# A change to a kernel

A Trainium2 kernel in raw Bass. Each change is traced through the code before it is run; then its result is given, and at the end why.

## The kernel

This version passes the check below. Parts that the changes do not touch are left out, as marked.

~~~python
from contextlib import ExitStack
import concourse.bass as bass
from concourse import mybir
ALU = mybir.AluOpType
ACT = mybir.ActivationFunctionType
F32 = mybir.dt.float32
BF16 = mybir.dt.bfloat16
FP8 = mybir.dt.float8e4
U8 = mybir.dt.uint8
P = 128
N = 1024
F = 128
NT = N // P
HALF = 512
BLK = 5
PAT = 1 << BLK
NBLK = -(-P // BLK)
PADDED = NBLK * BLK
PARTS = 3
CODE = PARTS * PAT
NO_EDGE = -1.0e10
D1 = 64
PAIRS = P // 2
QUADS = 4
GROUPS = PAIRS // QUADS
RSLOTS = 4
NO_ATT = -1.0e22
EPS = 1e-5
def wait_apart(eng, sem, value, ready):
    eng.wait_ge(sem, value)
    eng.sem_inc(ready, 1)
EXP_AT, PROBS_AT, ATTEND_AT = 6, 10, 13
TABLES_AT = (16, 20)
ROW_MAX_AT = 4
SCORES_FROM = 6
TABLE_AT = 4
def hidden_place(t, c):
    return (2 * (t * QUADS + c) + 1) * NBLK // (2 * PAIRS)
def score_place(t, h):
    return max(SCORES_FROM + t, hidden_place(t, QUADS - 1) + 3 + h)
SCORES = [(t, h) for t in range(GROUPS) for h in range(2)]
# ... lines 42 to 53 left out
PRE = 3
UNITS = NBLK + 3
ALONE = PRE + UNITS * NT + 2
RING = (UNITS + 1) * NT + 2
LOOKS = NBLK * NT
BESIDE = LOOKS + NT
SPLIT = [(0, 16), (16, NBLK)]
TILE_GROUPS = NT * GROUPS
SLOTS = 3
LAG = 2
HOTS = 4
AFTER_TABLES = NBLK - 1 - TABLES_AT[1] + 1
# ... lines 66 to 114 left out
    slot = (start + at) % SLOTS
# ... lines 116 to 146 left out
def graph_layers_0_1(nc, B, x, adj, w1, w2, a_col, code_w, pat_bias, at_d, x2_d):
    with ExitStack() as ctx:
        def sb(name, shape, dt=F32):
            return ctx.enter_context(nc.sbuf_tensor(name, shape, dt))
        def sem(name):
            return ctx.enter_context(nc.semaphore(name))
        def psum(name):
            return ctx.enter_context(nc.psum_tensor(name, [P, N], F32))
# ... lines 155 to 170 left out
        ident = sb("ident0", [P, P])
# ... lines 172 to 176 left out
        stats = sb("stats", [P, 2, NT, 6])
        mv = sb("mv", [P, 2, NT, 2])
        rstd = sb("rstd", [P, 2, NT])
        power = sb("power", [P, NT])
# ... lines 181 to 198 left out
        adj_loaded, x_loaded, x_kept = sem("adj_loaded"), sem("x_loaded"), sem("x_kept")
# ... lines 200 to 276 left out
            def load_adj(half, b, it):
                pool.dma_start(adj_sb[:, bass.ds(half * NT + it, 1), :],
                               adj[bass.ds(b, 1), bass.ds(it * P, P), :].rearrange("o p j -> p o j")
                               ).then_inc(adj_loaded, 16)
# ... lines 281 to 292 left out
            def rsqrt(i, n):
                wait_apart(pool, norm_aggr[i], n + 1, pool_passed)
                pool.tensor_scalar(rstd[:, i, :], mv[:, i, :, 1], EPS, None, ALU.add).then_inc(norm_eps[i], 1)
                wait_apart(pool, norm_eps[i], n + 1, pool_passed)
                pool.tensor_tensor(rstd[:, i, :], rstd[:, i, :], power[:, :], ALU.pow).then_inc(norm_rstd[i], 1)
# ... lines 298 to 405 left out
            def copy_turned(b0, b1, it, known, pos):
                if known >= 2:
                    act.wait_ge(look_full, att_number(b0, b1, it - 1, known - 1) + 1)
                act.wait_ge(unit_full, before(b0, b1, it, known) + (pos + 1))
                ring = ring_of(known, b0, b1, "probs")
                act.activation(prT[:, :, :], ring[:, :].rearrange("p (t i) -> p t i", t=NT),
                               ACT.Copy).then_inc(unit_free, 1)
# ... lines 413 to 621 left out
            def measure(i, n, z):
                for t in range(NT):
                    op = dve.bn_stats(stats[:, i, t, :], z[:, t, :])
                op.then_inc(norm_stats[i], 1)
                wait_apart(dve, norm_stats[i], n + 1, dve_passed)
                for t in range(NT):
                    op = dve.bn_aggr(mv[:, i, t, :], stats[:, i, t, :])
                op.then_inc(norm_aggr[i], 1)
            def normalise(i, n, z, dst):
                dve.wait_ge(norm_rstd[i], n + 1)
                for t in range(NT):
                    op = dve.tensor_scalar(dst[:, t, :], z[:, t, :], mv[:, i, t, 0:1], rstd[:, i, t:t + 1],
                                           ALU.subtract, ALU.mult)
                return op
# ... lines 636 to 738 left out
def code_constants():
# ... lines 740 to 748 left out
    return weights.reshape(P, NBLK, CODE), np.tile(1 - bits, PARTS).reshape(CODE, 1)
def graph_layers_2_3(nc, B, adj, at_d, x2_d, W2, b2, g2, be2, W3, b3, g3, be3, out):
    L2, L3 = W2.shape[1], W3.shape[1]
    PAIRED = B // 2
    with ExitStack() as ctx:
        def sb(name, shape, dt=F32):
            return ctx.enter_context(nc.sbuf_tensor(name, shape, dt))
        def sem(name):
            return ctx.enter_context(nc.semaphore(name))
        def sems(name):
            return [sem(f"{name}{q}") for q in range(2)]
        ps_h = ctx.enter_context(nc.psum_tensor("ps_h", [P, 2, N], F32))
        ps_g = ctx.enter_context(nc.psum_tensor("ps_g", [P, 2, N], F32))
        h2 = sb("h2", [P, B, N])
        affine = sb("affine", [P, 2])
        ident = sb("ident1", [P, P])
        power = sb("power1", [P, NT])
        hT = sb("hT", [P, 2, N])
        hw = sb("hw", [P, 2, PARTS, N], BF16)
        rest = sb("rest", [P, 2, N])
        x2_in = sb("x2_in", [P, 2, N])
        w2_sb = sb("w2_all", [P, L2, F])
        w3_sb = sb("w3_all", [P, L3, F])
        b2_sb, g2_sb, be2_sb = sb("b2_sb", [P, L2]), sb("g2_sb", [P, L2]), sb("be2_sb", [P, L2])
        b3_sb, g3_sb, be3_sb = (sb(n, [P, L3, F]) for n in ("b3_sb", "g3_sb", "be3_sb"))
        params_loaded = sem("params_loaded")
        ident_zero = sem("ident_zero")
        built = sem("built")
        passed = {e: sem(f"passed_{e}") for e in ("act", "dve", "pool", "pe")}
        affine_done = sem("affine_done")
        layer_2(nc, ctx, locals())
        layer_3(nc, ctx, locals())
def layer_2(nc, outer, v):
    B, L2, PAIRED = v["B"], v["L2"], v["PAIRED"]
    ps_h, ps_g, h2, affine, ident, power = (v[n] for n in ("ps_h", "ps_g", "h2", "affine", "ident", "power"))
    hT, hw, rest, x2_in = (v[n] for n in ("hT", "hw", "rest", "x2_in"))
    w2_sb, w3_sb, b2_sb, g2_sb, be2_sb = (v[n] for n in ("w2_sb", "w3_sb", "b2_sb", "g2_sb", "be2_sb"))
    at_d, x2_d, passed = v["at_d"], v["x2_d"], v["passed"]
    params_loaded, ident_zero, built, affine_done = (v[n] for n in ("params_loaded", "ident_zero", "built", "affine_done"))
    loads = [(w2_sb, v["W2"]), (w3_sb, v["W3"]), (b2_sb, v["b2"]), (g2_sb, v["g2"]), (be2_sb, v["be2"]),
             (v["b3_sb"], v["b3"]), (v["g3_sb"], v["g3"]), (v["be3_sb"], v["be3"])]
    with ExitStack() as ctx:
        def sb(name, shape, dt=F32):
            return ctx.enter_context(nc.sbuf_tensor(name, shape, dt))
        def sem(name):
            return ctx.enter_context(nc.semaphore(name))
        at = sb("at", [P, 2, NT, N], FP8)
        stats = sb("bn_st", [P, 2 * B, 6])
        mv = sb("bn_mv", [P, 2])
        rstd = sb("bn_rstd", [P, 1])
# ... lines 799 to 803 left out
        hin_done, hw_done, high_done = sem("hin_done"), sem("hw_done"), sem("high_done")
        rest_done, mid_done, split_done = sem("rest_done"), sem("mid_done"), sem("split_done")
        sum_done, relu_done = sem("sum_done"), sem("relu_done")
# ... lines 807 to 809 left out
        def pipelined(eng, l, first, ahead, behind):
            ahead(l, first, 0)
            with eng.Fori(0, PAIRED - 1) as i:
                for q in range(2):
                    ahead(l, i * 2 + q + 1, 1 - q)
                    behind(l, i * 2 + q, q)
            ahead(l, B - 1, 1)
            behind(l, B - 2, 0)
            behind(l, B - 1, 1)
# ... lines 819 to 847 left out
        def _(pool):
            pool.memset(ident[:, :], 0.0).then_inc(ident_zero, 1)
            pool.memset(power[:, :], -0.5).then_inc(built, 1)
            pool.wait_ge(ident_zero, 1)
            pool.affine_select(out=ident[:, :], in_=ident[:, :], compare_op=ALU.not_equal, fill=1.0,
                               base=0, pattern=[[-1, P]], channel_multiplier=1).then_inc(built, 1)
            pool.wait_ge(built, 2)
            with pool.Fori(0, L2) as l:
                wait_apart(pool, bn_aggr_done, l + 1, passed["pool"])
                pool.tensor_scalar(rstd[:, :], mv[:, 1:2], EPS, None, ALU.add).then_inc(bn_eps_added, 1)
                wait_apart(pool, bn_eps_added, l + 1, passed["pool"])
                pool.tensor_tensor(rstd[:, :], rstd[:, :], power[:, 0:1], ALU.pow).then_inc(bn_rstd_done, 1)
        @block.tensor
        def _(pe):
            pe.wait_ge(built, 2)
            pe.wait_ge(params_loaded, 16 * len(loads))
            def turn_x2(b, q):
                pe.wait_ge(x2_in_loaded[q], (b - q) * 8 + 16)
                for t in range(NT):
                    mm = pe.transpose(ps_h[:, q, t * P:(t + 1) * P], x2_in[:, q, t * F:(t + 1) * F], ident[:, :])
                mm.then_inc(x2_turned, 1)
            for q in range(2):
                turn_x2(q, q)
            with pe.Fori(1, PAIRED) as i:
                for q in range(2):
                    pe.wait_ge(x2_copied, i * 2 + q - 1)
                    turn_x2(i * 2 + q, q)
            def project(l, b, q):
                pe.wait_ge(hin_done, l * B + b + 1)
                for t in range(NT):
                    mm = pe.matmul(ps_h[:, q, t * P:(t + 1) * P], hT[:, q, t * P:(t + 1) * P],
                                   w2_sb[:, bass.ds(l, 1), :].rearrange("p o f -> p (o f)"),
                                   start=True, stop=True)
                mm.then_inc(hw_done, 1)
            def neighbours(l, b, q):
                wait_apart(pe, split_done, l * B + b + 1, passed["pe"])
                wait_apart(pe, at_loaded[q], l * (8 * B) + (b - q) * 8 + 16, passed["pe"])
                for k in range(NT):
                    for part in range(PARTS):
                        for h in range(2):
                            mm = pe.matmul(ps_g[:, q, h * HALF:(h + 1) * HALF], hw[:, q, part, k * P:(k + 1) * P],
                                           at[:, q, h * NT // 2:(h + 1) * NT // 2, k * P:(k + 1) * P],
                                           start=(k, part) == (0, 0), stop=(k, part) == (NT - 1, PARTS - 1))
                mm.then_inc(sum_done, 1)
            with pe.Fori(0, L2) as l:
                pipelined(pe, l, 0, project, neighbours)
        @block.scalar
        def _(act):
            act.wait_ge(x2_copied, B)
            act.wait_ge(params_loaded, 16 * len(loads))
            def row(b):
                return h2[:, bass.ds(b, 1), :].rearrange("p o n -> p (o n)")
            def enter(l, b, q):
                act.activation(hT[:, q, :], row(b), ACT.Identity, bias=affine[:, 1:2],
                               scale=affine[:, 0:1]).then_inc(hin_done, 1)
                act.wait_ge(hw_done, l * B + b + 1)
                act.activation(hw[:, q, 0, :], ps_h[:, q, :], ACT.Copy).then_inc(high_done, 1)
            def leave(l, b, q):
                wait_apart(act, sum_done, l * B + b + 1, passed["act"])
                act.activation(row(b), ps_g[:, q, :], ACT.Relu, bias=b2_sb[:, bass.ds(l, 1)]
                               ).then_inc(relu_done, 1)
            with act.Fori(0, L2) as l:
                act.wait_ge(affine_done, l + 1)
                pipelined(act, l, 0, enter, leave)
# ... lines 912 to 923 left out
            def split(l, b, q):
                s = l * B + b + 1
                dve.wait_ge(high_done, s)
                dve.tensor_tensor(rest[:, q, :], ps_h[:, q, :], hw[:, q, 0, :], ALU.subtract).then_inc(rest_done, 1)
                dve.wait_ge(rest_done, s)
                dve.tensor_copy(hw[:, q, 1, :], rest[:, q, :]).then_inc(mid_done, 1)
                dve.wait_ge(mid_done, s)
                dve.tensor_tensor(hw[:, q, 2, :], rest[:, q, :], hw[:, q, 1, :], ALU.subtract).then_inc(split_done, 1)
            def measure(l, b, q):
                dve.wait_ge(relu_done, l * B + b + 1)
                for h in range(2):
                    op = dve.bn_stats(stats[:, bass.ds(b * 2 + h, 1), :].rearrange("p o s -> p (o s)"),
                                      h2[:, bass.ds(b, 1), h * HALF:(h + 1) * HALF].rearrange("p o n -> p (o n)"))
                op.then_inc(bn_stats_done, 1)
# ... lines 938 to 948 left out
def layer_3(nc, outer, v):
    B, L2, L3, PAIRED = v["B"], v["L2"], v["L3"], v["PAIRED"]
    ps_h, ps_g, h2, affine, ident, power = (v[n] for n in ("ps_h", "ps_g", "h2", "affine", "ident", "power"))
    hT, hw, rest, x2_in = (v[n] for n in ("hT", "hw", "rest", "x2_in"))
    w3_sb, b3_sb, g3_sb, be3_sb = (v[n] for n in ("w3_sb", "b3_sb", "g3_sb", "be3_sb"))
    adj, x2_d, out, passed = v["adj"], v["x2_d"], v["out"], v["passed"]
    built, affine_done = v["built"], v["affine_done"]
    STAGES = L3 + 2
    with ExitStack() as ctx:
        def sb(name, shape, dt=F32):
            return ctx.enter_context(nc.sbuf_tensor(name, shape, dt))
        def sem(name):
            return ctx.enter_context(nc.semaphore(name))
        def sems(name):
            return [sem(f"l3_{name}{q}") for q in range(2)]
        adj_in = [sb(f"adj_in{q}", [P, NT, N], BF16) for q in range(2)]
        x3 = sb("x3", [P, 2, N])
        h = sb("h", [P, 2, N])
        hb = sb("hb", [P, 2, N])
        z = sb("z3", [P, 2, N])
        res = sb("res", [P, 2, N])
        stats = sb("st3", [P, 2, NT, 6])
        mv = sb("mv3", [P, 2, NT, 2])
        rstd = sb("rstd3", [P, 2, NT])
        adj_loaded, x2_loaded = sems("adj_loaded"), sems("x2_loaded")
        y_done, y_turned = sems("y_done"), sems("y_turned")
        z_done, st_done, mv_done = sems("z_done"), sems("st_done"), sems("mv_done")
        eps_done, rstd_done, norm_done = sems("eps_done"), sems("rstd_done"), sems("norm_done")
        scaled, shifted = sems("scaled"), sems("shifted")
        h_done, h_turned, hT_done = sems("h_done"), sems("h_turned"), sems("hT_done")
        hb_done = sems("hb_done")
        hw_done, high_done = sems("hw_done"), sems("high_done")
        rest_done, mid_done, split_done = sems("rest_done"), sems("mid_done"), sems("split_done")
        sum_done, out_stored = sems("sum_done"), sems("out_stored")
        block = ctx.enter_context(nc.Block())
        def by_node(t):
            return t.rearrange("p (t f) -> p t f", t=NT)
        @block.sync
        def _(sp):
            def load_x2(b, q):
                sp.dma_start(x2_in[:, q, :], x2_d[bass.ds(b, 1), :, :].rearrange("o p n -> p (o n)")
                             ).then_inc(x2_loaded[q], 16)
            for q in range(2):
                load_x2(q, q)
            def pair(i, last):
                if not last:
                    for q in range(2):
                        sp.wait_ge(z_done[q], i * STAGES + 1)
                        load_x2(i * 2 + 2 + q, q)
                for q in range(2):
                    sp.wait_ge(norm_done[q], i * STAGES + STAGES)
                    sp.dma_start(out[bass.ds(i * 2 + q, 1), :, :].rearrange("o (t p) f -> p (o t) f", p=P),
                                 by_node(res[:, q, :])).then_inc(out_stored[q], 16)
            with sp.Fori(0, PAIRED - 1) as i:
                pair(i, False)
            pair(PAIRED - 1, True)
            for q in range(2):
                sp.wait_ge(out_stored[q], 16 * PAIRED)
        @block.gpsimd
        def _(pool):
            def load_adj(b, q):
                pool.dma_start(adj_in[q][:, :, :], adj[bass.ds(b, 1), :, :].rearrange("o (t p) j -> p (o t) j", p=P)
                               ).then_inc(adj_loaded[q], 16)
            def rsqrt(n, q):
                wait_apart(pool, mv_done[q], n + 1, passed["pool"])
                pool.tensor_scalar(rstd[:, q, :], mv[:, q, :, 1], EPS, None, ALU.add).then_inc(eps_done[q], 1)
                wait_apart(pool, eps_done[q], n + 1, passed["pool"])
                pool.tensor_tensor(rstd[:, q, :], rstd[:, q, :], power[:, :], ALU.pow).then_inc(rstd_done[q], 1)
            def add_bias(i, l, q):
                wait_apart(pool, h_done[q], i * (L3 + 1) + l + 1, passed["pool"])
                pool.tensor_tensor(by_node(hb[:, q, :]), by_node(h[:, q, :]),
                                   b3_sb[:, l:l + 1, :].broadcast_to([P, NT, F]), ALU.add).then_inc(hb_done[q], 1)
            for q in range(2):
                load_adj(q, q)
            def pair(i, last):
                for q in range(2):
                    rsqrt(i * STAGES, q)
                for l in range(L3):
                    add_bias(i, l, 0)
                    if l > 0:
                        rsqrt(i * STAGES + l, 1)
                    add_bias(i, l, 1)
                    rsqrt(i * STAGES + 1 + l, 0)
                rsqrt(i * STAGES + L3, 1)
                if not last:
                    for q in range(2):
                        wait_apart(pool, sum_done[q], i * L3 + L3, passed["pool"])
                        load_adj(i * 2 + 2 + q, q)
                for q in range(2):
                    rsqrt(i * STAGES + STAGES - 1, q)
            with pool.Fori(0, PAIRED - 1) as i:
                pair(i, False)
            pair(PAIRED - 1, True)
        @block.tensor
        def _(pe):
            def turn(src, q):
                for t in range(NT):
                    mm = pe.transpose(ps_h[:, q, t * P:(t + 1) * P], src[:, q, t * P:(t + 1) * P], ident[:, :])
                return mm
            def project(i, l, q):
                pe.wait_ge(h_done[q], i * (L3 + 1) + l + 1)
                turn(h, q).then_inc(h_turned[q], 1)
                pe.wait_ge(hT_done[q], i * L3 + l + 1)
                for t in range(NT):
                    mm = pe.matmul(ps_h[:, q, t * P:(t + 1) * P], hT[:, q, t * P:(t + 1) * P], w3_sb[:, l, :],
                                   start=True, stop=True)
                mm.then_inc(hw_done[q], 1)
            def neighbours(i, l, q):
                pe.wait_ge(split_done[q], i * L3 + l + 1)
                if l == 0:
                    pe.wait_ge(adj_loaded[q], i * 16 + 16)
                for j in range(NT):
                    for k in range(NT):
                        for part in range(PARTS):
                            mm = pe.matmul(ps_g[:, q, j * P:(j + 1) * P], adj_in[q][:, k, j * P:(j + 1) * P],
                                           hw[:, q, part, k * P:(k + 1) * P],
                                           start=(k, part) == (0, 0), stop=(k, part) == (NT - 1, PARTS - 1))
                mm.then_inc(sum_done[q], 1)
            with pe.Fori(0, PAIRED) as i:
                for q in range(2):
                    pe.wait_ge(y_done[q], i + 1)
                    turn(hT, q).then_inc(y_turned[q], 1)
                for l in range(L3):
                    for q in range(2):
                        project(i, l, q)
                        neighbours(i, l, q)
        @block.scalar
        def _(act):
            def enter(i, q):
                b = i * 2 + q
                act.activation(hT[:, q, :], h2[:, bass.ds(b, 1), :].rearrange("p o n -> p (o n)"), ACT.Identity,
                               bias=affine[:, 1:2], scale=affine[:, 0:1]).then_inc(y_done[q], 1)
            def keep(i, q):
                act.wait_ge(norm_done[q], i * STAGES + 1)
                act.activation(h[:, q, :], x3[:, q, :], ACT.Copy).then_inc(h_done[q], 1)
            def feed(i, l, q):
                act.wait_ge(h_turned[q], i * L3 + l + 1)
                act.activation(hT[:, q, :], ps_h[:, q, :], ACT.Copy).then_inc(hT_done[q], 1)
                act.wait_ge(hw_done[q], i * L3 + l + 1)
                act.activation(hw[:, q, 0, :], ps_h[:, q, :], ACT.Copy).then_inc(high_done[q], 1)
            def relu(i, l, q):
                act.wait_ge(shifted[q], i * L3 + l + 1)
                act.activation(h[:, q, :], z[:, q, :], ACT.Relu).then_inc(h_done[q], 1)
            with act.Fori(0, PAIRED) as i:
                for q in range(2):
                    enter(i, q)
                for q in range(2):
                    keep(i, q)
                for l in range(L3):
                    feed(i, l, 0)
                    if l > 0:
                        relu(i, l - 1, 1)
                    feed(i, l, 1)
                    relu(i, l, 0)
                relu(i, L3 - 1, 1)
        @block.vector
        def _(dve):
            def normalise(i, n, q, dst):
                s = i * STAGES + n + 1
                dve.wait_ge(z_done[q], s)
                for t in range(NT):
                    op = dve.bn_stats(stats[:, q, t, :], z[:, q, t * F:(t + 1) * F])
                op.then_inc(st_done[q], 1)
                wait_apart(dve, st_done[q], s, passed["dve"])
                for t in range(NT):
                    op = dve.bn_aggr(mv[:, q, t, :], stats[:, q, t, :])
                op.then_inc(mv_done[q], 1)
                dve.wait_ge(rstd_done[q], s)
                for t in range(NT):
                    op = dve.tensor_scalar(dst[:, q, t * F:(t + 1) * F], z[:, q, t * F:(t + 1) * F],
                                           mv[:, q, t, 0:1], rstd[:, q, t:t + 1], ALU.subtract, ALU.mult)
                op.then_inc(norm_done[q], 1)
            def enter(i, q):
                dve.wait_ge(y_turned[q], i + 1)
                dve.wait_ge(x2_loaded[q], i * 16 + 16)
                dve.tensor_tensor(z[:, q, :], ps_h[:, q, :], x2_in[:, q, :], ALU.add).then_inc(z_done[q], 1)
                normalise(i, 0, q, x3)
            def split(i, l, q):
                s = i * L3 + l + 1
                dve.wait_ge(high_done[q], s)
                dve.tensor_tensor(rest[:, q, :], ps_h[:, q, :], hw[:, q, 0, :], ALU.subtract).then_inc(rest_done[q], 1)
                dve.wait_ge(rest_done[q], s)
                dve.tensor_copy(hw[:, q, 1, :], rest[:, q, :]).then_inc(mid_done[q], 1)
                dve.wait_ge(mid_done[q], s)
                dve.tensor_tensor(hw[:, q, 2, :], rest[:, q, :], hw[:, q, 1, :], ALU.subtract
                                  ).then_inc(split_done[q], 1)
            def finish(i, l, q):
                s = i * L3 + l + 1
                dve.wait_ge(hb_done[q], s)
                dve.wait_ge(sum_done[q], s)
                dve.tensor_tensor(z[:, q, :], ps_g[:, q, :], hb[:, q, :], ALU.add).then_inc(z_done[q], 1)
                normalise(i, 1 + l, q, z)
                dve.wait_ge(norm_done[q], i * STAGES + l + 2)
                dve.tensor_tensor(by_node(z[:, q, :]), by_node(z[:, q, :]),
                                  g3_sb[:, l:l + 1, :].broadcast_to([P, NT, F]), ALU.mult).then_inc(scaled[q], 1)
                dve.wait_ge(scaled[q], s)
                dve.tensor_tensor(by_node(z[:, q, :]), by_node(z[:, q, :]),
                                  be3_sb[:, l:l + 1, :].broadcast_to([P, NT, F]), ALU.add).then_inc(shifted[q], 1)
            def leave(i, q):
                dve.wait_ge(h_done[q], i * (L3 + 1) + L3 + 1)
                dve.tensor_tensor(z[:, q, :], h[:, q, :], x3[:, q, :], ALU.add).then_inc(z_done[q], 1)
                normalise(i, STAGES - 1, q, res)
            with dve.Fori(0, PAIRED) as i:
                for q in range(2):
                    enter(i, q)
                for l in range(L3):
                    split(i, l, 0)
                    if l > 0:
                        finish(i, l - 1, 1)
                    split(i, l, 1)
                    finish(i, l, 0)
                finish(i, L3 - 1, 1)
                for q in range(2):
                    leave(i, q)
                for q in range(2):
                    dve.wait_ge(out_stored[q], i * 16 + 16)
def kernel(**inputs):
# ... lines 1166 to 1170 left out
    code, bias = code_constants()
# ... lines 1172 to 1191 left out
    args = [nc.dram_tensor(n, v.shape, mybir.dt.from_np(v.dtype), kind="ExternalInput").ap()
            for n, v in arrays.items()]
    out = nc.dram_tensor("out", arrays["x_in"].shape, F32, kind="ExternalOutput").ap()
    program(nc, *args, out)
    return run_bass_kernel_spmd(nc, [arrays], core_ids=[0]).results[0]["out"]
def program(nc, x, adj, w1, w2, a, code, bias, W2, b2, g2, be2, W3, b3, g3, be3, out):
    B = x.shape[0]
    at_d = nc.dram_tensor("adj_turned", (B * NT, P, N), U8).ap()
    x2_d = nc.dram_tensor("x2_rows", (B, P, N), F32).ap()
# ... lines 1201 to 1203 left out
~~~

## The check

Each version is built for the chip and then run in the instruction-level simulator with its race detector on. The run must end, and the outputs must be finite and agree with the reference within bounds. A version can fail by a data race, a semaphore race, a deadlock, NaN or inf, wrong values, a read of memory that it has not written, or a refusal by the build. The simulator fills memory that was never written with NaN and refuses most reads of bytes that still belong to an earlier tile.

## Change 1, to the kernel above

~~~diff
--- before.py
+++ after.py
@@ -897,9 +897,10 @@
             act.wait_ge(params_loaded, 16 * len(loads))
             def row(b):
                 return h2[:, bass.ds(b, 1), :].rearrange("p o n -> p (o n)")
-            def enter(l, b, q):
+            def enter(b, q):
                 act.activation(hT[:, q, :], row(b), ACT.Identity, bias=affine[:, 1:2],
                                scale=affine[:, 0:1]).then_inc(hin_done, 1)
+            def high(l, b, q):
                 act.wait_ge(hw_done, l * B + b + 1)
                 act.activation(hw[:, q, 0, :], ps_h[:, q, :], ACT.Copy).then_inc(high_done, 1)
             def leave(l, b, q):
@@ -908,7 +909,18 @@
                                ).then_inc(relu_done, 1)
             with act.Fori(0, L2) as l:
                 act.wait_ge(affine_done, l + 1)
-                pipelined(act, l, 0, enter, leave)
+                enter(0, 0)
+                high(l, 0, 0)
+                enter(1, 1)
+                with act.Fori(0, PAIRED - 1) as i:
+                    for q in range(2):
+                        b = i * 2 + q
+                        high(l, b + 1, 1 - q)
+                        enter(b + 2, q)
+                        leave(l, b, q)
+                high(l, B - 1, 1)
+                leave(l, B - 2, 0)
+                leave(l, B - 1, 1)
         @block.vector
         def _(dve):
             dve.wait_ge(params_loaded, 16 * len(loads))
@@ -947,221 +959,309 @@
                 dve.tensor_tensor(affine[:, 1:2], be2_sb[:, bass.ds(l, 1)], prod[:, :], ALU.subtract
                                   ).then_inc(affine_done, 1)
 def layer_3(nc, outer, v):
-    B, L2, L3, PAIRED = v["B"], v["L2"], v["L3"], v["PAIRED"]
+    B, L3 = v["B"], v["L3"]
     ps_h, ps_g, h2, affine, ident, power = (v[n] for n in ("ps_h", "ps_g", "h2", "affine", "ident", "power"))
     hT, hw, rest, x2_in = (v[n] for n in ("hT", "hw", "rest", "x2_in"))
     w3_sb, b3_sb, g3_sb, be3_sb = (v[n] for n in ("w3_sb", "b3_sb", "g3_sb", "be3_sb"))
     adj, x2_d, out, passed = v["adj"], v["x2_d"], v["out"], v["passed"]
-    built, affine_done = v["built"], v["affine_done"]
-    STAGES = L3 + 2
+    IN_FLIGHT = 4
+    ROUNDS = B // IN_FLIGHT
+    STEPS = L3 * IN_FLIGHT
+    ENTER_LAYER = min(1, L3 - 1)
+    assert B % IN_FLIGHT == 0 and L3 >= 2
     with ExitStack() as ctx:
         def sb(name, shape, dt=F32):
             return ctx.enter_context(nc.sbuf_tensor(name, shape, dt))
         def sem(name):
-            return ctx.enter_context(nc.semaphore(name))
-        def sems(name):
-            return [sem(f"l3_{name}{q}") for q in range(2)]
-        adj_in = [sb(f"adj_in{q}", [P, NT, N], BF16) for q in range(2)]
-        x3 = sb("x3", [P, 2, N])
-        h = sb("h", [P, 2, N])
-        hb = sb("hb", [P, 2, N])
-        z = sb("z3", [P, 2, N])
-        res = sb("res", [P, 2, N])
-        stats = sb("st3", [P, 2, NT, 6])
-        mv = sb("mv3", [P, 2, NT, 2])
-        rstd = sb("rstd3", [P, 2, NT])
-        adj_loaded, x2_loaded = sems("adj_loaded"), sems("x2_loaded")
-        y_done, y_turned = sems("y_done"), sems("y_turned")
-        z_done, st_done, mv_done = sems("z_done"), sems("st_done"), sems("mv_done")
-        eps_done, rstd_done, norm_done = sems("eps_done"), sems("rstd_done"), sems("norm_done")
-        scaled, shifted = sems("scaled"), sems("shifted")
-        h_done, h_turned, hT_done = sems("h_done"), sems("h_turned"), sems("hT_done")
-        hb_done = sems("hb_done")
-        hw_done, high_done = sems("hw_done"), sems("high_done")
-        rest_done, mid_done, split_done = sems("rest_done"), sems("mid_done"), sems("split_done")
-        sum_done, out_stored = sems("sum_done"), sems("out_stored")
+            return ctx.enter_context(nc.semaphore("l3_" + name))
+        adj_in = [sb(f"adj_in{q}", [P, NT, N], BF16) for q in range(IN_FLIGHT)]
+        h = sb("h", [P, IN_FLIGHT, N])
+        z = sb("z3", [P, IN_FLIGHT, N])
+        stats = sb("st3", [P, 3, NT, 6])
+        mv = sb("mv3", [P, 3, NT, 2])
+        rstd = sb("rstd3", [P, 3, NT])
+        adj_loaded = [sem(f"adj_loaded{q}") for q in range(IN_FLIGHT)]
+        x2_loaded = [sem(f"x2_loaded{q}") for q in range(2)]
+        out_stored, z_free = sem("out_stored"), sem("z_free")
+        y_done, y_turned, y_added, x3_done = sem("y_done"), sem("y_turned"), sem("y_added"), sem("x3_done")
+        last_h, x3_added, out_done = sem("last_h"), sem("x3_added"), sem("out_done")
+        h_done, h_turned, hT_done, hb_done = sem("h_done"), sem("h_turned"), sem("hT_done"), sem("hb_done")
+        hw_done, high_done, rest_done = sem("hw_done"), sem("high_done"), sem("rest_done")
+        mid_done, split_done = sem("mid_done"), sem("split_done")
+        sum_done, sum_read = sem("sum_done"), sem("sum_read")
+        scaled, shifted, layer_normed = sem("scaled"), sem("shifted"), sem("layer_normed")
+        IN, LAYER, OUT = range(3)
+        summed = [y_added, None, x3_added]
+        normed = [x3_done, layer_normed, out_done]
+        st_done, mv_done, eps_done, rstd_done = ([sem(f"{name}{k}") for k in range(3)]
+                                                 for name in ("st_done", "mv_done", "eps_done", "rstd_done"))
         block = ctx.enter_context(nc.Block())
         def by_node(t):
             return t.rearrange("p (t f) -> p t f", t=NT)
+        def row(b):
+            return h2[:, bass.ds(b, 1), :].rearrange("p o n -> p (o n)")
         @block.sync
         def _(sp):
             def load_x2(b, q):
-                sp.dma_start(x2_in[:, q, :], x2_d[bass.ds(b, 1), :, :].rearrange("o p n -> p (o n)")
-                             ).then_inc(x2_loaded[q], 16)
-            for q in range(2):
+                sp.dma_start(x2_in[:, q % 2, :], x2_d[bass.ds(b, 1), :, :].rearrange("o p n -> p (o n)")
+                             ).then_inc(x2_loaded[q % 2], 16)
+            sp.sem_inc(z_free, IN_FLIGHT)
+            for q in range(IN_FLIGHT):
+                if q >= 2:
+                    sp.wait_ge(x3_done, q - 1)
                 load_x2(q, q)
-            def pair(i, last):
-                if not last:
-                    for q in range(2):
-                        sp.wait_ge(z_done[q], i * STAGES + 1)
-                        load_x2(i * 2 + 2 + q, q)
-                for q in range(2):
-                    sp.wait_ge(norm_done[q], i * STAGES + STAGES)
-                    sp.dma_start(out[bass.ds(i * 2 + q, 1), :, :].rearrange("o (t p) f -> p (o t) f", p=P),
-                                 by_node(res[:, q, :])).then_inc(out_stored[q], 16)
-            with sp.Fori(0, PAIRED - 1) as i:
-                pair(i, False)
-            pair(PAIRED - 1, True)
-            for q in range(2):
-                sp.wait_ge(out_stored[q], 16 * PAIRED)
+            def store(i):
+                for q in range(IN_FLIGHT):
+                    sp.wait_ge(out_done, i * IN_FLIGHT + q + 1)
+                    sp.dma_start(out[bass.ds(i * IN_FLIGHT + q, 1), :, :].rearrange("o (t p) f -> p (o t) f", p=P),
+                                 by_node(z[:, q, :])).then_inc(out_stored, 16)
+                    sp.wait_ge(out_stored, i * (16 * IN_FLIGHT) + 16 * (q + 1))
+                    sp.sem_inc(z_free, 1)
+            with sp.Fori(0, ROUNDS - 1) as i:
+                for q in range(IN_FLIGHT):
+                    sp.wait_ge(x3_done, i * IN_FLIGHT + IN_FLIGHT + q - 1)
+                    load_x2(i * IN_FLIGHT + IN_FLIGHT + q, q)
+                store(i)
+            store(ROUNDS - 1)
         @block.gpsimd
         def _(pool):
             def load_adj(b, q):
                 pool.dma_start(adj_in[q][:, :, :], adj[bass.ds(b, 1), :, :].rearrange("o (t p) j -> p (o t) j", p=P)
                                ).then_inc(adj_loaded[q], 16)
-            def rsqrt(n, q):
-                wait_apart(pool, mv_done[q], n + 1, passed["pool"])
-                pool.tensor_scalar(rstd[:, q, :], mv[:, q, :, 1], EPS, None, ALU.add).then_inc(eps_done[q], 1)
-                wait_apart(pool, eps_done[q], n + 1, passed["pool"])
-                pool.tensor_tensor(rstd[:, q, :], rstd[:, q, :], power[:, :], ALU.pow).then_inc(rstd_done[q], 1)
-            def add_bias(i, l, q):
-                wait_apart(pool, h_done[q], i * (L3 + 1) + l + 1, passed["pool"])
-                pool.tensor_tensor(by_node(hb[:, q, :]), by_node(h[:, q, :]),
-                                   b3_sb[:, l:l + 1, :].broadcast_to([P, NT, F]), ALU.add).then_inc(hb_done[q], 1)
-            for q in range(2):
+            def rsqrt(kind, n):
+                wait_apart(pool, mv_done[kind], n + 1, passed["pool"])
+                pool.tensor_scalar(rstd[:, kind, :], mv[:, kind, :, 1], EPS, None, ALU.add
+                                   ).then_inc(eps_done[kind], 1)
+                wait_apart(pool, eps_done[kind], n + 1, passed["pool"])
+                pool.tensor_tensor(rstd[:, kind, :], rstd[:, kind, :], power[:, :], ALU.pow
+                                   ).then_inc(rstd_done[kind], 1)
+            def add_bias(n, s, b):
+                l, q = s // IN_FLIGHT, s % IN_FLIGHT
+                wait_apart(pool, h_done, n + 1, passed["pool"])
+                if l == 0:
+                    wait_apart(pool, z_free, b + 1, passed["pool"])
+                pool.tensor_tensor(by_node(z[:, q, :]), by_node(h[:, q, :]),
+                                   b3_sb[:, l:l + 1, :].broadcast_to([P, NT, F]), ALU.add).then_inc(hb_done, 1)
+            for q in range(IN_FLIGHT):
                 load_adj(q, q)
-            def pair(i, last):
-                for q in range(2):
-                    rsqrt(i * STAGES, q)
-                for l in range(L3):
-                    add_bias(i, l, 0)
-                    if l > 0:
-                        rsqrt(i * STAGES + l, 1)
-                    add_bias(i, l, 1)
-                    rsqrt(i * STAGES + 1 + l, 0)
-                rsqrt(i * STAGES + L3, 1)
-                if not last:
-                    for q in range(2):
-                        wait_apart(pool, sum_done[q], i * L3 + L3, passed["pool"])
-                        load_adj(i * 2 + 2 + q, q)
-                for q in range(2):
-                    rsqrt(i * STAGES + STAGES - 1, q)
-            with pool.Fori(0, PAIRED - 1) as i:
-                pair(i, False)
-            pair(PAIRED - 1, True)
+            for q in range(IN_FLIGHT):
+                rsqrt(IN, q)
+            for s in range(2):
+                add_bias(s, s, s)
+            def work(i, last):
+                for s in range(STEPS):
+                    l, q = s // IN_FLIGHT, s % IN_FLIGHT
+                    if l == L3 - 1 and q > 0:
+                        rsqrt(OUT, i * IN_FLIGHT + q - 1)
+                    rsqrt(LAYER, i * STEPS + s)
+                    if l == ENTER_LAYER and not last:
+                        rsqrt(IN, i * IN_FLIGHT + IN_FLIGHT + q)
+                    if l == L3 - 1 and not last:
+                        wait_apart(pool, sum_done, i * STEPS + s + 1, passed["pool"])
+                        load_adj(i * IN_FLIGHT + IN_FLIGHT + q, q)
+                    if s + 2 < STEPS:
+                        add_bias(i * STEPS + s + 2, s + 2, i * IN_FLIGHT + s + 2)
+                    elif not last:
+                        add_bias(i * STEPS + s + 2, s + 2 - STEPS, i * IN_FLIGHT + IN_FLIGHT + s + 2 - STEPS)
+                rsqrt(OUT, i * IN_FLIGHT + IN_FLIGHT - 1)
+            with pool.Fori(0, ROUNDS - 1) as i:
+                work(i, False)
+            work(ROUNDS - 1, True)
         @block.tensor
         def _(pe):
-            def turn(src, q):
+            def turn_y(b, q, slot):
+                pe.wait_ge(y_done, b + 1)
                 for t in range(NT):
-                    mm = pe.transpose(ps_h[:, q, t * P:(t + 1) * P], src[:, q, t * P:(t + 1) * P], ident[:, :])
-                return mm
-            def project(i, l, q):
-                pe.wait_ge(h_done[q], i * (L3 + 1) + l + 1)
-                turn(h, q).then_inc(h_turned[q], 1)
-                pe.wait_ge(hT_done[q], i * L3 + l + 1)
+                    mm = pe.transpose(ps_g[:, slot, t * P:(t + 1) * P], hT[:, slot, t * P:(t + 1) * P], ident[:, :])
+                mm.then_inc(y_turned, 1)
+            def turn(n, s):
+                q = s % IN_FLIGHT
+                pe.wait_ge(h_done, n + 1)
                 for t in range(NT):
-                    mm = pe.matmul(ps_h[:, q, t * P:(t + 1) * P], hT[:, q, t * P:(t + 1) * P], w3_sb[:, l, :],
-                                   start=True, stop=True)
-                mm.then_inc(hw_done[q], 1)
-            def neighbours(i, l, q):
-                pe.wait_ge(split_done[q], i * L3 + l + 1)
-                if l == 0:
+                    mm = pe.transpose(ps_h[:, s % 2, t * P:(t + 1) * P], h[:, q, t * P:(t + 1) * P], ident[:, :])
+                mm.then_inc(h_turned, 1)
+            def project(n, s):
+                l = s // IN_FLIGHT
+                pe.wait_ge(hT_done, n + 1)
+                for t in range(NT):
+                    mm = pe.matmul(ps_h[:, s % 2, t * P:(t + 1) * P], hT[:, s % 2, t * P:(t + 1) * P],
+                                   w3_sb[:, l, :], start=True, stop=True)
+                mm.then_inc(hw_done, 1)
+            def neighbours(i, s, q):
+                if s < IN_FLIGHT:
                     pe.wait_ge(adj_loaded[q], i * 16 + 16)
+                pe.wait_ge(sum_read, i * STEPS + s + 1)
                 for j in range(NT):
                     for k in range(NT):
                         for part in range(PARTS):
-                            mm = pe.matmul(ps_g[:, q, j * P:(j + 1) * P], adj_in[q][:, k, j * P:(j + 1) * P],
-                                           hw[:, q, part, k * P:(k + 1) * P],
+                            mm = pe.matmul(ps_g[:, s % 2, j * P:(j + 1) * P], adj_in[q][:, k, j * P:(j + 1) * P],
+                                           hw[:, s % 2, part, k * P:(k + 1) * P],
                                            start=(k, part) == (0, 0), stop=(k, part) == (NT - 1, PARTS - 1))
-                mm.then_inc(sum_done[q], 1)
-            with pe.Fori(0, PAIRED) as i:
-                for q in range(2):
-                    pe.wait_ge(y_done[q], i + 1)
-                    turn(hT, q).then_inc(y_turned[q], 1)
-                for l in range(L3):
-                    for q in range(2):
-                        project(i, l, q)
-                        neighbours(i, l, q)
+                mm.then_inc(sum_done, 1)
+            for q in range(IN_FLIGHT):
+                if q >= 2:
+                    pe.wait_ge(y_added, q - 1)
+                turn_y(q, q, q % 2)
+            turn(0, 0)
+            project(0, 0)
+            turn(1, 1)
+            pe.wait_ge(y_added, IN_FLIGHT)
+            def work(i, last):
+                for s in range(STEPS):
+                    l, q = s // IN_FLIGHT, s % IN_FLIGHT
+                    n = i * STEPS + s
+                    if s + 1 < STEPS or not last:
+                        project(n + 1, (s + 1) % STEPS)
+                    pe.wait_ge(split_done, n + 1)
+                    if s + 2 < STEPS or not last:
+                        turn(n + 2, (s + 2) % STEPS)
+                    before = s - 1 - ENTER_LAYER * IN_FLIGHT
+                    if 0 <= before < IN_FLIGHT and not last:
+                        pe.wait_ge(y_added, i * IN_FLIGHT + IN_FLIGHT + before + 1)
+                    neighbours(i, s, q)
+                    if l == ENTER_LAYER and not last:
+                        pe.wait_ge(sum_read, n + 2)
+                        turn_y(i * IN_FLIGHT + IN_FLIGHT + q, q, (s + 1) % 2)
+            with pe.Fori(0, ROUNDS - 1) as i:
+                work(i, False)
+            work(ROUNDS - 1, True)
         @block.scalar
         def _(act):
-            def enter(i, q):
-                b = i * 2 + q
-                act.activation(hT[:, q, :], h2[:, bass.ds(b, 1), :].rearrange("p o n -> p (o n)"), ACT.Identity,
-                               bias=affine[:, 1:2], scale=affine[:, 0:1]).then_inc(y_done[q], 1)
-            def keep(i, q):
-                act.wait_ge(norm_done[q], i * STAGES + 1)
-                act.activation(h[:, q, :], x3[:, q, :], ACT.Copy).then_inc(h_done[q], 1)
-            def feed(i, l, q):
-                act.wait_ge(h_turned[q], i * L3 + l + 1)
-                act.activation(hT[:, q, :], ps_h[:, q, :], ACT.Copy).then_inc(hT_done[q], 1)
-                act.wait_ge(hw_done[q], i * L3 + l + 1)
-                act.activation(hw[:, q, 0, :], ps_h[:, q, :], ACT.Copy).then_inc(high_done[q], 1)
-            def relu(i, l, q):
-                act.wait_ge(shifted[q], i * L3 + l + 1)
-                act.activation(h[:, q, :], z[:, q, :], ACT.Relu).then_inc(h_done[q], 1)
-            with act.Fori(0, PAIRED) as i:
-                for q in range(2):
-                    enter(i, q)
-                for q in range(2):
-                    keep(i, q)
-                for l in range(L3):
-                    feed(i, l, 0)
-                    if l > 0:
-                        relu(i, l - 1, 1)
-                    feed(i, l, 1)
-                    relu(i, l, 0)
-                relu(i, L3 - 1, 1)
+            def enter(b, slot):
+                act.activation(hT[:, slot, :], row(b), ACT.Identity,
+                               bias=affine[:, 1:2], scale=affine[:, 0:1]).then_inc(y_done, 1)
+            def keep(b, q):
+                wait_apart(act, x3_done, b + 1, passed["act"])
+                act.activation(h[:, q, :], row(b), ACT.Copy).then_inc(h_done, 1)
+            def copy_turned(n, s):
+                act.wait_ge(h_turned, n + 1)
+                act.activation(hT[:, s % 2, :], ps_h[:, s % 2, :], ACT.Copy).then_inc(hT_done, 1)
+            def high(n, s):
+                act.wait_ge(hw_done, n + 1)
+                act.activation(hw[:, s % 2, 0, :], ps_h[:, s % 2, :], ACT.Copy).then_inc(high_done, 1)
+            for q in range(IN_FLIGHT):
+                if q >= 2:
+                    act.wait_ge(y_turned, q - 1)
+                enter(q, q % 2)
+            for q in range(IN_FLIGHT):
+                keep(q, q)
+            copy_turned(0, 0)
+            high(0, 0)
+            copy_turned(1, 1)
+            high(1, 1)
+            copy_turned(2, 2)
+            def work(i, last):
+                for s in range(STEPS):
+                    l, q = s // IN_FLIGHT, s % IN_FLIGHT
+                    n = i * STEPS + s
+                    if l == ENTER_LAYER and not last:
+                        enter(i * IN_FLIGHT + IN_FLIGHT + q, (s + 1) % 2)
+                    if s + 2 < STEPS or not last:
+                        high(n + 2, (s + 2) % STEPS)
+                    if l == L3 - 1 and q > 0 and not last:
+                        swap(i, q - 1)
+                    if s + 3 < STEPS or not last:
+                        copy_turned(n + 3, (s + 3) % STEPS)
+                    act.wait_ge(shifted, n + 1)
+                    act.activation(h[:, q, :], z[:, q, :], ACT.Relu).then_inc(
+                        last_h if l == L3 - 1 else h_done, 1)
+                if not last:
+                    swap(i, IN_FLIGHT - 1)
+            def swap(i, q):
+                act.wait_ge(x3_added, i * IN_FLIGHT + q + 1)
+                keep(i * IN_FLIGHT + IN_FLIGHT + q, q)
+            with act.Fori(0, ROUNDS - 1) as i:
+                work(i, False)
+            work(ROUNDS - 1, True)
         @block.vector
         def _(dve):
-            def normalise(i, n, q, dst):
-                s = i * STAGES + n + 1
-                dve.wait_ge(z_done[q], s)
+            dve.sem_inc(sum_read, 2)
+            def measure(kind, n, src):
                 for t in range(NT):
-                    op = dve.bn_stats(stats[:, q, t, :], z[:, q, t * F:(t + 1) * F])
-                op.then_inc(st_done[q], 1)
-                wait_apart(dve, st_done[q], s, passed["dve"])
+                    op = dve.bn_stats(stats[:, kind, t, :], src[:, t * F:(t + 1) * F])
+                op.then_inc(st_done[kind], 1)
+                wait_apart(dve, st_done[kind], n + 1, passed["dve"])
                 for t in range(NT):
-                    op = dve.bn_aggr(mv[:, q, t, :], stats[:, q, t, :])
-                op.then_inc(mv_done[q], 1)
-                dve.wait_ge(rstd_done[q], s)
+                    op = dve.bn_aggr(mv[:, kind, t, :], stats[:, kind, t, :])
+                op.then_inc(mv_done[kind], 1)
+            def normalise(kind, n, src, dst):
+                wait_apart(dve, rstd_done[kind], n + 1, passed["dve"])
                 for t in range(NT):
-                    op = dve.tensor_scalar(dst[:, q, t * F:(t + 1) * F], z[:, q, t * F:(t + 1) * F],
-                                           mv[:, q, t, 0:1], rstd[:, q, t:t + 1], ALU.subtract, ALU.mult)
-                op.then_inc(norm_done[q], 1)
-            def enter(i, q):
-                dve.wait_ge(y_turned[q], i + 1)
-                dve.wait_ge(x2_loaded[q], i * 16 + 16)
-                dve.tensor_tensor(z[:, q, :], ps_h[:, q, :], x2_in[:, q, :], ALU.add).then_inc(z_done[q], 1)
-                normalise(i, 0, q, x3)
-            def split(i, l, q):
-                s = i * L3 + l + 1
-                dve.wait_ge(high_done[q], s)
-                dve.tensor_tensor(rest[:, q, :], ps_h[:, q, :], hw[:, q, 0, :], ALU.subtract).then_inc(rest_done[q], 1)
-                dve.wait_ge(rest_done[q], s)
-                dve.tensor_copy(hw[:, q, 1, :], rest[:, q, :]).then_inc(mid_done[q], 1)
-                dve.wait_ge(mid_done[q], s)
-                dve.tensor_tensor(hw[:, q, 2, :], rest[:, q, :], hw[:, q, 1, :], ALU.subtract
-                                  ).then_inc(split_done[q], 1)
-            def finish(i, l, q):
-                s = i * L3 + l + 1
-                dve.wait_ge(hb_done[q], s)
-                dve.wait_ge(sum_done[q], s)
-                dve.tensor_tensor(z[:, q, :], ps_g[:, q, :], hb[:, q, :], ALU.add).then_inc(z_done[q], 1)
-                normalise(i, 1 + l, q, z)
-                dve.wait_ge(norm_done[q], i * STAGES + l + 2)
+                    op = dve.tensor_scalar(dst[:, t * F:(t + 1) * F], src[:, t * F:(t + 1) * F],
+                                           mv[:, kind, t, 0:1], rstd[:, kind, t:t + 1], ALU.subtract, ALU.mult)
+                op.then_inc(normed[kind], 1)
+            def add_y(b, q, loads, slot):
+                dve.wait_ge(x2_loaded[q % 2], loads * 16)
+                dve.wait_ge(y_turned, b + 1)
+                dve.tensor_tensor(x2_in[:, q % 2, :], ps_g[:, slot, :], x2_in[:, q % 2, :], ALU.add
+                                  ).then_inc(y_added, 1)
+            def measure_x3(b, q):
+                dve.wait_ge(y_added, b + 1)
+                measure(IN, b, x2_in[:, q % 2, :])
+            def make_x3(b, q):
+                normalise(IN, b, x2_in[:, q % 2, :], row(b))
+            def split(n, s):
+                dve.wait_ge(high_done, n + 1)
+                dve.tensor_tensor(rest[:, s % 2, :], ps_h[:, s % 2, :], hw[:, s % 2, 0, :], ALU.subtract
+                                  ).then_inc(rest_done, 1)
+                dve.wait_ge(rest_done, n + 1)
+                dve.tensor_copy(hw[:, s % 2, 1, :], rest[:, s % 2, :]).then_inc(mid_done, 1)
+                dve.wait_ge(mid_done, n + 1)
+                dve.tensor_tensor(hw[:, s % 2, 2, :], rest[:, s % 2, :], hw[:, s % 2, 1, :], ALU.subtract
+                                  ).then_inc(split_done, 1)
+            def add_sum(n, s, q):
+                dve.wait_ge(hb_done, n + 1)
+                dve.wait_ge(sum_done, n + 1)
+                dve.tensor_tensor(z[:, q, :], ps_g[:, s % 2, :], z[:, q, :], ALU.add).then_inc(sum_read, 1)
+                dve.wait_ge(sum_read, n + 3)
+                measure(LAYER, n, z[:, q, :])
+            def finish(n, l, q):
+                normalise(LAYER, n, z[:, q, :], z[:, q, :])
+                dve.wait_ge(layer_normed, n + 1)
                 dve.tensor_tensor(by_node(z[:, q, :]), by_node(z[:, q, :]),
-                                  g3_sb[:, l:l + 1, :].broadcast_to([P, NT, F]), ALU.mult).then_inc(scaled[q], 1)
-                dve.wait_ge(scaled[q], s)
+                                  g3_sb[:, l:l + 1, :].broadcast_to([P, NT, F]), ALU.mult).then_inc(scaled, 1)
+                dve.wait_ge(scaled, n + 1)
                 dve.tensor_tensor(by_node(z[:, q, :]), by_node(z[:, q, :]),
-                                  be3_sb[:, l:l + 1, :].broadcast_to([P, NT, F]), ALU.add).then_inc(shifted[q], 1)
-            def leave(i, q):
-                dve.wait_ge(h_done[q], i * (L3 + 1) + L3 + 1)
-                dve.tensor_tensor(z[:, q, :], h[:, q, :], x3[:, q, :], ALU.add).then_inc(z_done[q], 1)
-                normalise(i, STAGES - 1, q, res)
-            with dve.Fori(0, PAIRED) as i:
-                for q in range(2):
-                    enter(i, q)
-                for l in range(L3):
-                    split(i, l, 0)
-                    if l > 0:
-                        finish(i, l - 1, 1)
-                    split(i, l, 1)
-                    finish(i, l, 0)
-                finish(i, L3 - 1, 1)
-                for q in range(2):
-                    leave(i, q)
-                for q in range(2):
-                    dve.wait_ge(out_stored[q], i * 16 + 16)
+                                  be3_sb[:, l:l + 1, :].broadcast_to([P, NT, F]), ALU.add).then_inc(shifted, 1)
+            def add_x3(b, q):
+                wait_apart(dve, last_h, b + 1, passed["dve"])
+                dve.tensor_tensor(z[:, q, :], h[:, q, :], row(b), ALU.add).then_inc(x3_added, 1)
+                dve.wait_ge(x3_added, b + 1)
+                measure(OUT, b, z[:, q, :])
+            def make_result(b, q):
+                normalise(OUT, b, z[:, q, :], z[:, q, :])
+            for q in range(IN_FLIGHT):
+                add_y(q, q, q // 2 + 1, q % 2)
+                measure_x3(q, q)
+                make_x3(q, q)
+            split(0, 0)
+            split(1, 1)
+            def work(i, last):
+                for s in range(STEPS):
+                    l, q = s // IN_FLIGHT, s % IN_FLIGHT
+                    n = i * STEPS + s
+                    b = i * IN_FLIGHT + q
+                    entering = l == ENTER_LAYER and not last
+                    leaving = l == L3 - 1 and q > 0
+                    if leaving:
+                        add_x3(b - 1, q - 1)
+                    add_sum(n, s, q)
+                    if entering:
+                        add_y(b + IN_FLIGHT, q, i * 2 + 2 + q // 2 + 1, (s + 1) % 2)
+                    if s + 2 < STEPS or not last:
+                        split(n + 2, (s + 2) % STEPS)
+                    if entering:
+                        measure_x3(b + IN_FLIGHT, q)
+                    finish(n, l, q)
+                    if leaving:
+                        make_result(b - 1, q - 1)
+                    if entering:
+                        make_x3(b + IN_FLIGHT, q)
+                add_x3(i * IN_FLIGHT + IN_FLIGHT - 1, IN_FLIGHT - 1)
+                make_result(i * IN_FLIGHT + IN_FLIGHT - 1, IN_FLIGHT - 1)
+            with dve.Fori(0, ROUNDS - 1) as i:
+                work(i, False)
+            work(ROUNDS - 1, True)
 def kernel(**inputs):
     import numpy as np
     import concourse.bacc as bacc
~~~

### Trace

1. The diff, hunk by hunk.
 - Scalar queue of layer_2: `enter` splits into `enter(b, q)` and `high(l, b, q)`. `enter(b + 2, q)` now precedes `leave(l, b, q)`. This touches hT, hw, ps_h, hin_done and high_done.
 - layer_3 allocation: four graphs in flight. adj_in becomes 4 tiles; h and z become 4 rows; x3, hb and res disappear. x3 moves into h2 rows, y into x2_in, and the result and bias sum into z.
 - sync: x2 loads are gated on x3_done; stores are gated on out_done and release z through z_free.
 - gpsimd: `rsqrt(kind, n)`, `add_bias` into z, reloads of adj_in.
 - tensor: y turns through ps_g; turn runs two steps ahead and project one.
 - scalar and vector: matching reorder, with sum_read starting at 2.

2. layer_2: does `enter(b+2, q)` overwrite hT[q] too early? Its last reader is project(b), and `high(l, b, q)` earlier on the queue waited hw_done ≥ l*B+b+1. For b=0, high(l,0,0) precedes enter(2,0). The last trip has i=PAIRED-2 and q=1, so b=B-3 and enter(B-1,1). Each row is entered once per layer.

3. Can project(b+2), released sooner, overwrite ps_h[q] before split(b) reads it? PE order is project(b+1), neighbours(b), project(b+2), and neighbours(b) waits split_done ≥ l*B+b+1. That closes it. hw[q] is rewritten by high(b+2) after hw_done b+3, behind neighbours(b) on PE, and the Trainium skill's TensorE page has matmuls completing in program order. ps_g[q] is rewritten by neighbours(b+2), behind split(b+2), behind high(b+2), which follows leave(b) on ScalarE, a strict FIFO.

4. Space. Rows per partition: adj_in 4×16384 = 65536, h 16384, z 16384, total 98304 bytes. The old set was 32768+5×8192 = 73728. Growth is 24 KiB plus a few hundred bytes of statistics. The outer total depends on `[P, B, N]`, L2 and L3, whose values are not printed, so it cannot be formed. PSUM stays at ps_h 8 KiB plus ps_g 8 KiB, the full 16 KiB.

5. Prologue. x2_in[0] holds graph 0, and load 2 waits x3_done ≥ 1, after the last tensor_scalar of graph 0. ACT enter(2) waits y_turned ≥ 1 before rewriting hT[0]. PE turn_y(2) waits y_added ≥ 1 before ps_g[0] is rewritten. copy_turned(0) rewrites hT[0] after h_turned ≥ 1, and turn(0,0) follows all turn_y on PE. Neighbours start after `pe.wait_ge(y_added, IN_FLIGHT)`. Every row of h2 read by `keep` was written by make_x3 (x3_done b+1).

6. ps_h and hT in the steady state. turn(n+2) writes ps_h[s%2], whose readers are high(n) and split(n); PE waits split_done ≥ n+1. project(n+1) writes the slot read by copy_turned(n+1), with wait hT_done ≥ n+2. copy_turned(n+3) writes hT[(s+1)%2], also used by turn_y of step s. It waits h_turned ≥ n+4, and turn(n+3) is issued in PE step s+1, behind that turn_y. enter in step s uses the slot after high(n+1), which saw hw_done n+2.

7. ps_g. sum_read holds 2 plus finished add_sums, so `n + 1` means add_sum(n-2) is done, the reader of the same slot. n=0 needs 1 and n=1 needs 2, both met by the initial increment. turn_y waits n+2, so add_sum(n-1) has freed slot (s+1)%2. The next neighbours has before = s-1-4: for s=5, before=0 and y_added ≥ i*4+5; for s=8, before=3 and y_added ≥ i*4+8.

8. What if STEPS were 8? Then s=8 does not exist in the round, and next round's s=0 gives before=-5, with no y_added wait; turn_y of q=3 used slot 0, which neighbours(0) then writes. h_done 11, waited by turn at that point, comes from swap(2), whose x3_added precedes add_y(7) on DVE. With L3=2 this would be an unordered overwrite. W3's depth is not printed and the assertion permits L3 ≥ 2, so the question stays conditional; at L3 ≥ 3 step 8 exists and the wait stands.

9. h and z. relu(n) writes h[q] after shifted n+1, behind hb_done and sum_done, hence behind turn(n) and add_bias(n). add_bias(n+2) writes z[q] after h_done ≥ n+3, which is relu(n-2) at l>0, the last reader of that z. At l=0 it waits z_free ≥ b+1: graph 4 needs 5, reached once out_stored ≥ 16 has been waited. The h_done count: four keeps, then one per non-final relu, with swap supplying the other four; last layer relus go to last_h. Indices match across rounds.

10. Does z_free create a cycle? Pool reaches add_bias for graph 4 at step STEPS-2, after rsqrt(OUT, 0) at STEPS-3 and rsqrt(OUT, 1) at STEPS-2. DVE make_result(0) ends step STEPS-3. The sync queue has finished its loads by then, since x3_done is produced in layer 1. No wait points forward. The last graph's add_bias comes in step 1 of the next round, after rsqrt(OUT, 3).

11. Other waits. ACT step s waits high(n+2), from PE project in step s+1; that needs hT_done n+3 from ACT step s-1 and the end of PE step s, whose turn_y needs only y_done from the start of ACT step s. swap(q-1) waits x3_added from the start of DVE step s, which needs last_h from ACT step s-1. DVE split(n+2) waits that same high. Pool's OUT, LAYER, IN order equals DVE's measuring order. No cycle appears, and in the last round the `not last` guards drop both sides together.

12. x2_loaded: entering q=0 in round 0 needs 3×16, the third load on parity 0, gated by x3_done ≥ 3; q=2 needs 64, gated by x3_done ≥ 5. One load per semaphore is in flight. adj_in[q] reloads after sum_done n+1 of the final layer, and PE waits i*16+16.

13. Statistics slots. rstd[kind] is rewritten by Pool after the next mv_done. For LAYER, finish already waited layer_normed. For IN and OUT, DVE is strict FIFO and add_y or add_x3 with a self wait stands between. GpSimd operands remain SBUF only, and PSUM is read by ScalarE or VectorE with one PSUM input each.

14. Weighing. No certain fault was found; the only opening is L3=2, at the round seam, and space rests on unprinted sizes. The riskiest new access is turn_y into ps_g, closed by `pe.wait_ge(sum_read, n + 2)` and the `before` wait. The forecast is a pass.

Verdict before the run: it passes the check (chance of passing: 75 in 100).

### Result

The version passed the check.

## Why change 1 passed

A near version failed with a data race:

~~~text
RaceCondition: Single-core race (core 0)
WRITE(z3) without proper synchronization with prior op READ(z3) that updates l3_out_stored2 to 16, but this WRITE only waited on l3_out_stored2 >= 0. The prior op is SDMA packets on HWDGE queue of SP (qSPDynamicHW) engines 0,1,2,3,4,5,6,7,8,9,10,11,12,13,14,15 (#263 on engine 0).
[cut]
~~~

From that version to this one (the hunks that bear on the fault; 2 others are left out):

~~~diff
--- before.py
+++ after.py
@@ -983,5 +983,5 @@
         adj_loaded = [sem(f"adj_loaded{q}") for q in range(IN_FLIGHT)]
         x2_loaded = [sem(f"x2_loaded{q}") for q in range(2)]
-        out_stored = [sem(f"out_stored{q}") for q in range(IN_FLIGHT)]
+        out_stored, z_free = sem("out_stored"), sem("z_free")
         y_done, y_turned, y_added, x3_done = sem("y_done"), sem("y_turned"), sem("y_added"), sem("x3_done")
         last_h, x3_added, out_done = sem("last_h"), sem("x3_added"), sem("out_done")
@@ -1006,4 +1006,5 @@
                 sp.dma_start(x2_in[:, q % 2, :], x2_d[bass.ds(b, 1), :, :].rearrange("o p n -> p (o n)")
                              ).then_inc(x2_loaded[q % 2], 16)
+            sp.sem_inc(z_free, IN_FLIGHT)
             for q in range(IN_FLIGHT):
                 if q >= 2:
@@ -1014,5 +1015,7 @@
                     sp.wait_ge(out_done, i * IN_FLIGHT + q + 1)
                     sp.dma_start(out[bass.ds(i * IN_FLIGHT + q, 1), :, :].rearrange("o (t p) f -> p (o t) f", p=P),
-                                 by_node(z[:, q, :])).then_inc(out_stored[q], 16)
+                                 by_node(z[:, q, :])).then_inc(out_stored, 16)
+                    sp.wait_ge(out_stored, i * (16 * IN_FLIGHT) + 16 * (q + 1))
+                    sp.sem_inc(z_free, 1)
             with sp.Fori(0, ROUNDS - 1) as i:
                 for q in range(IN_FLIGHT):
@@ -1035,9 +1036,9 @@
                 pool.tensor_tensor(rstd[:, kind, :], rstd[:, kind, :], power[:, :], ALU.pow
                                    ).then_inc(rstd_done[kind], 1)
-            def add_bias(n, s, i):
+            def add_bias(n, s, b):
                 l, q = s // IN_FLIGHT, s % IN_FLIGHT
                 wait_apart(pool, h_done, n + 1, passed["pool"])
-                if l == 0 and i is not None:
-                    pool.wait_ge(out_stored[q], i * 16 + 16)
+                if l == 0:
+                    wait_apart(pool, z_free, b + 1, passed["pool"])
                 pool.tensor_tensor(by_node(z[:, q, :]), by_node(h[:, q, :]),
                                    b3_sb[:, l:l + 1, :].broadcast_to([P, NT, F]), ALU.add).then_inc(hb_done, 1)
@@ -1060,7 +1061,7 @@
                         load_adj(i * IN_FLIGHT + IN_FLIGHT + q, q)
                     if s + 2 < STEPS:
-                        add_bias(i * STEPS + s + 2, s + 2, None)
+                        add_bias(i * STEPS + s + 2, s + 2, i * IN_FLIGHT + s + 2)
                     elif not last:
-                        add_bias(i * STEPS + s + 2, s + 2 - STEPS, i)
+                        add_bias(i * STEPS + s + 2, s + 2 - STEPS, i * IN_FLIGHT + IN_FLIGHT + s + 2 - STEPS)
                 rsqrt(OUT, i * IN_FLIGHT + IN_FLIGHT - 1)
             with pool.Fori(0, ROUNDS - 1) as i:
~~~

The easiest place to break is the first write of a z row in a later round. `add_bias` writes `z[:, q, :]` on GpSimd while the store that reads that row may still be in flight.

In the near version only calls with a real `i` waited on `out_stored[q]`. The `s + 2 < STEPS` branch passed `None`, so rows 2 and 3 at layer 0 had no wait. The message fits: a WRITE(z3) "only waited on l3_out_stored2 >= 0" after the store's READ(z3). It does not name the writer; likely it is `add_bias` for row 2 in the second round.

In this version every l = 0 call runs `wait_apart(pool, z_free, b + 1, passed["pool"])`. Graph 6 (i = 1, s = 0) needs z_free ≥ 7: the initial 4 plus three releases. The third release follows `sp.wait_ge(out_stored, ...)` at 48, after graph 2's store.

One `out_stored` serves all stores safely because each is awaited before the next is issued. The rule is the DMA page's: only the full increment means the whole transfer is done, and when two DMAs in flight share a semaphore, a wait for the first one's count can pass before the first has landed. The ordering itself is read from the code.

On a chip. No chip run of this version is shown, and a pass in the simulator leaves that open.

The trace in hindsight. The forecast was right. Steps 9 and 10 decided it: graph 4 needs z_free 5, and step 10 also covers row 3's `add_bias` in step 1 of the next round, one of the two rows the near version left unguarded. Row 2 was not counted.

Step 11 is false in "needs only y_done": that `turn_y` also stands behind `pe.wait_ge(sum_read, n + 2)`, which is `add_sum(n-1)` in DVE step s-1, and behind the waits of `neighbours`. No cycle follows.

Step 14 ranked `turn_y` riskiest, while the near run failed at z.

The pass settles the space doubt of step 4 for this instance. Step 8's seam at L3 = 2 stays open, since L3 is not printed.

To carry over. When a result is stored from a buffer that a later round refills, check that every branch making the first refill of each row waits for that row's store, including branches that run ahead across the round boundary.
